# A change to a kernel

A Trainium2 kernel in Tile for eight cores. Each change is traced through the code before it is run; then its result is given, and at the end why.

## The inputs

From the reference program:

~~~python
kernel_name = 'mk_macaron_d1_jaxref_r8_67fd59'
_drawn_inputs = setup_float32
def setup_float32(seed: int=0):
    np.random.seed(seed)
    _w = jnp.asarray
    def _L0_attn_setup():
        import jax, jax.numpy as jnp
        import numpy as np
        K_FACTOR = 0.5
        key = jax.random.key(0)
        k1, k2, k3, k4 = jax.random.split(key, 4)
        B, S, H, I = (1, 256, 512, 1376)
        x = jax.random.normal(k1, (B, S, H), dtype=jnp.float32)
        w_gate = jax.random.normal(k2, (I, H), dtype=jnp.float32) * 0.02
        w_up = jax.random.normal(k3, (I, H), dtype=jnp.float32) * 0.02
        w_down = jax.random.normal(k4, (H, I), dtype=jnp.float32) * 0.02
        return {'x': x, 'w_gate': w_gate, 'w_up': w_up, 'w_down': w_down}
    _L0_attn_in = _L0_attn_setup()
    def _L0_ffn_setup():
        import jax, jax.numpy as jnp
        import numpy as np
        BATCH, SEQ, D = (2, 256, 512)
        K, TOPK, RANK = (64, 16, 16)
        ALPHA = 32.0
        SCALING = ALPHA / RANK
        key = jax.random.key(0)
        k1, k2, k3, k4 = jax.random.split(key, 4)
        x = jax.random.normal(k1, (BATCH, SEQ, D), dtype=jnp.float32)
        A = jax.random.normal(k2, (K, RANK, D), dtype=jnp.float32) * 0.02
        B = jax.random.normal(k3, (K, D, RANK), dtype=jnp.float32) * 0.02
        Wr = jax.random.normal(k4, (K, D), dtype=jnp.float32) * 0.02
        return {'x': x, 'A': A, 'B': B, 'Wr': Wr}
    _L0_ffn_in = _L0_ffn_setup()
    _d = {'L0_attn_x': _L0_attn_in['x'], 'L0_attn_w_gate': _L0_attn_in['w_gate'], 'L0_attn_w_up': _L0_attn_in['w_up'], 'L0_attn_w_down': _L0_attn_in['w_down'], 'L0_ffn_A': _L0_ffn_in['A'], 'L0_ffn_B': _L0_ffn_in['B'], 'L0_ffn_Wr': _L0_ffn_in['Wr']}
    _x0 = _d['L0_attn_x']
    _d['L0_attn_x'] = jax.random.normal(jax.random.fold_in(jax.random.key(0), 1), (8, 256, 512), dtype=_x0.dtype)
    del _x0
    return _d
def setup_float32(seed=0):
    import zlib
    import numpy as np
    out = dict(_drawn_inputs(seed))
    spreads = {}
    factors = {'L0_ffn_A': 2.862, 'L0_ffn_B': 2.707, 'L0_ffn_Wr': 3.135}
    for name, (base, spread) in spreads.items():
        noise = np.random.default_rng([zlib.crc32(name.encode()), seed]).standard_normal(out[name].shape)
        drawn = base * np.exp(spread * noise) if base else spread * noise
        out[name] = jnp.asarray(drawn.astype(out[name].dtype))
    for name, factor in factors.items():
        out[name] = (out[name] * factor).astype(out[name].dtype)
    return out
def setup_inputs():
    return {k: jnp.asarray(v).astype(jnp.bfloat16) for k, v in setup_float32(0).items()}
~~~

## The kernel

This version passes the check below.

~~~python
from contextlib import ExitStack
from concourse import mybir
from concourse.dve_ops import TENSOR_TENSOR_REDUCE_ADD_ADD
from concourse.masks import make_identity
F32 = mybir.dt.float32
BF = mybir.dt.bfloat16
I32 = mybir.dt.int32
OP = mybir.AluOpType
AF = mybir.ActivationFunctionType
ALL = ("core_a", "core_b", "hbm")
GROUPS = [list(range(8))]
N = 1376
NH = N // 2
KZERO = N // 2
ROUNDS = 8
def input_shard_spec():
    return {
        "L0_attn_x": (ALL, None, None),
        "L0_attn_w_gate": (ALL, None),
        "L0_attn_w_up": (ALL, None),
        "L0_attn_w_down": (ALL, None),
        "L0_ffn_A": (ALL, None, None),
        "L0_ffn_B": (ALL, None, None),
        "L0_ffn_Wr": (ALL, None),
    }
def kernel(tc, ins, outs):
    nc = tc.nc
    x_in, wg_in, wu_in, wd_in = (ins["L0_attn_" + n] for n in ("x", "w_gate", "w_up", "w_down"))
    a_in, b_in, wr_in = (ins["L0_ffn_" + n] for n in ("A", "B", "Wr"))
    out = outs[0]
    with (
        tc.sbuf_pool(name="w", bufs=1) as wp,
        tc.sbuf_pool(name="work", bufs=2) as sp,
        tc.sbuf_pool(name="small", bufs=4) as mp,
        tc.psum_pool(name="ps", bufs=1) as pp,
        ExitStack() as stack,
    ):
        xt = wp.tile([128, 2, 512], BF, name="xt")
        al = wp.tile([128, 512], BF, name="al")
        wrl = wp.tile([8, 512], BF, name="wrl")
        bl = wp.tile([128, 4, 8, 16], BF, name="bl")
        wgl = wp.tile([86, 2, 512], BF, name="wgl")
        wul = wp.tile([86, 2, 512], BF, name="wul")
        wdl = wp.tile([64, N], BF, name="wdl")
        nc.sync.dma_start(out=al[:], in_=a_in.rearrange("k r d -> (k r) d"))
        nc.scalar.dma_start(out=wrl[:], in_=wr_in[:, :])
        for c in range(4):
            eng = nc.scalar if c % 2 else nc.sync
            eng.dma_start(out=bl[:, c], in_=b_in[:, c * 128 : (c + 1) * 128, :].rearrange("k p r -> p k r"))
        nc.scalar.dma_start(out=xt[:], in_=x_in.rearrange("b (t p) d -> p (b t) d", p=128))
        nc.sync.dma_start(out=wgl[:], in_=wg_in.rearrange("(a p) d -> p a d", p=86))
        nc.sync.dma_start(out=wul[:], in_=wu_in.rearrange("(a p) d -> p a d", p=86))
        nc.sync.dma_start(out=wdl[:], in_=wd_in[:, :])
        ident = wp.tile([128, 128], BF, name="ident")
        make_identity(nc, ident[:])
        mhalf = wp.tile([128, 1], F32, name="mhalf")
        nc.gpsimd.memset(mhalf[:], -0.5)
        m_a = wp.tile([128, 4, 136], BF, name="m_a")
        m_b = wp.tile([128, 512], BF, name="m_b")
        m_g = wp.tile([128, 4, 172], BF, name="m_g")
        m_u = wp.tile([128, 4, 172], BF, name="m_u")
        m_d = wp.tile([128, 11, 64], BF, name="m_d")
        g_a = wp.tile([128, 8, 4, 136], BF, name="g_a")
        g_b = wp.tile([128, 8, 512], BF, name="g_b")
        g_g = wp.tile([128, 8, 4, 172], BF, name="g_g")
        g_u = wp.tile([128, 8, 4, 172], BF, name="g_u")
        g_d = wp.tile([128, 8, 11, 64], BF, name="g_d")
        every = [wp.tile([128, 8, 512], BF, name=f"every{t}") for t in range(2)]
        nc.vector.memset(m_d[:, 10, :], 0.0)
        def gather(cc, sem, dst, src, pat):
            inc = cc.remote_dma_broadcast_einops(dst, src, remote_sem=sem, repeat=pat)
            return inc
        def tr_tile():
            return pp.tile([128, 1024], BF, name="tr", bufs=2)
        cc = stack.enter_context(
            tc.collective(
                replica_groups=GROUPS,
                shared_outs=[g_a[:], g_b[:], g_g[:], g_u[:], g_d[:], every[0][:], every[1][:]],
                sems=7,
            )
        )
        if True:
            t = tr_tile()
            tv = t[:, 0:544].rearrange("p (c f) -> p c f", c=4)
            for c in range(4):
                nc.tensor.transpose(tv[:, c, 0:128], al[:, c * 128 : (c + 1) * 128], ident[:])
                nc.tensor.transpose(tv[:, c, 128:136], wrl[:, c * 128 : (c + 1) * 128], ident[:8, :8])
            nc.vector.tensor_copy(m_a[:], tv)
            incs = [gather(cc, cc.sems[0], g_a[:], m_a[:], "R p c f -> S p R c f")]
            t = tr_tile()
            for c in range(4):
                nc.tensor.transpose(
                    t[:, c * 128 : (c + 1) * 128], bl[:, c].rearrange("p k r -> p (k r)"), ident[:]
                )
            nc.scalar.copy(m_b[:], t[:, 0:512])
            incs.append(gather(cc, cc.sems[1], g_b[:], m_b[:], "R p f -> S p R f"))
            for i, (src, dst, gat) in enumerate(((wgl, m_g, g_g), (wul, m_u, g_u))):
                t = tr_tile()
                tv = t[:, 0:688].rearrange("p (c f) -> p c f", c=4)
                for c in range(4):
                    for a in range(2):
                        nc.tensor.transpose(
                            tv[:, c, a * 86 : (a + 1) * 86], src[:, a, c * 128 : (c + 1) * 128], ident[:86, :86]
                        )
                if i == 0:
                    nc.vector.tensor_copy(dst[:], tv)
                else:
                    nc.scalar.copy(dst[:], tv)
                incs.append(gather(cc, cc.sems[2 + i], gat[:], dst[:], "R p c f -> S p R c f"))
            t = tr_tile()
            tv = t[:, 0:704].rearrange("p (c f) -> p c f", c=11)
            for j in range(11):
                w = min(128, N - j * 128)
                nc.tensor.transpose(tv[:w, j, :], wdl[:, j * 128 : j * 128 + w], ident[:64, :64])
            nc.scalar.copy(m_d[:, 0:10], tv[:, 0:10])
            nc.scalar.copy(m_d[:96, 10], tv[:96, 10])
            incs.append(gather(cc, cc.sems[4], g_d[:], m_d[:], "R p c f -> S p R c f"))
            for s, inc, g in zip(cc.sems, incs, (g_a, g_b, g_g, g_u, g_d)):
                cc.wait_inc(s, inc, acquire=[g[:]])
        def layernorm_t(xin, key):
            st = mp.tile([128, 6], F32, name="st")
            mv = mp.tile([128, 2], F32, name="mv")
            nc.vector.bn_stats(st[:], xin)
            nc.vector.bn_aggr(mv[:], st[:])
            v = mp.tile([128, 1], F32, name="v")
            nc.vector.tensor_scalar(v[:], mv[:, 1:2], 1e-5, None, op0=OP.add)
            y = mp.tile([128, 1], F32, name="y")
            nc.gpsimd.tensor_tensor(y[:], v[:], mhalf[:], op=OP.pow)
            xh = sp.tile([128, 512], BF, name="xh")
            nc.vector.tensor_scalar(xh[:], xin, mv[:, 0:1], y[:], op0=OP.subtract, op1=OP.mult)
            t = tr_tile()
            for c in range(4):
                nc.tensor.transpose(t[:, c * 128 : (c + 1) * 128], xh[:, c * 128 : (c + 1) * 128], ident[:])
            xT = sp.tile([128, 4, 128], BF, name="xT")
            nc.scalar.copy(xT[:].rearrange("p c f -> p (c f)"), t[:, 0:512])
            return xT
        def experts(xin, dst):
            xT = layernorm_t(xin, "e")
            sc = pp.tile([128, 64], F32, name="sc", bufs=1)
            for c in range(4):
                nc.tensor.matmul(
                    sc[:].rearrange("p (r f) -> p r f", r=8), xT[:, c, :], g_a[:, :, c, 128:136],
                    start=c == 0, stop=c == 3,
                )
            hs = []
            for half in range(2):
                h = pp.tile([128, 512], F32, name="mm", bufs=5)
                for c in range(4):
                    nc.tensor.matmul(
                        h[:].rearrange("p (r f) -> p r f", r=4), xT[:, c, :],
                        g_a[:, 4 * half : 4 * half + 4, c, 0:128], start=c == 0, stop=c == 3,
                    )
                hs.append(h)
            m1 = mp.tile([128, 8], F32, name="m1")
            m2 = mp.tile([128, 8], F32, name="m2")
            s2 = mp.tile([128, 64], F32, name="s2")
            nc.vector.max(m1[:], sc[:])
            nc.vector.match_replace(s2[:], m1[:], sc[:], -3.0e38)
            nc.vector.max(m2[:], s2[:])
            nm = mp.tile([128, 1], F32, name="nm")
            nc.vector.tensor_scalar(nm[:], m1[:, 0:1], -1.0, None, op0=OP.mult)
            e = mp.tile([128, 64], F32, name="e")
            nc.scalar.activation(e[:], sc[:], AF.Exp, bias=nm[:])
            eg = mp.tile([128, 64], F32, name="eg")
            ssum = mp.tile([128, 1], F32, name="ssum")
            nc.vector.scalar_tensor_tensor(
                eg[:], sc[:], m2[:, 7:8], e[:], op0=OP.is_ge, op1=OP.mult, accum_out=ssum[:]
            )
            r = mp.tile([128, 1], F32, name="r")
            nc.vector.reciprocal(r[:], ssum[:])
            hg = sp.tile([128, 1024], BF, name="hg")
            for half in range(2):
                nc.vector.tensor_tensor(
                    hg[:, half * 512 : (half + 1) * 512].rearrange("p (k r) -> p k r", r=16),
                    hs[half][:].rearrange("p (k r) -> p k r", r=16),
                    eg[:, half * 32 : (half + 1) * 32].unsqueeze(2).to_broadcast([128, 32, 16]),
                    op=OP.mult,
                )
            hT = sp.tile([128, 1024], BF, name="hT")
            y = pp.tile([128, 512], F32, name="mm", bufs=5)
            for half in range(2):
                t = tr_tile()
                for j in range(4):
                    jj = half * 4 + j
                    nc.tensor.transpose(t[:, j * 128 : (j + 1) * 128], hg[:, jj * 128 : (jj + 1) * 128], ident[:])
                nc.scalar.copy(hT[:, half * 512 : (half + 1) * 512], t[:, 0:512])
                for j in range(4):
                    jj = half * 4 + j
                    nc.tensor.matmul(
                        y[:], hT[:, jj * 128 : (jj + 1) * 128], g_b[:, jj, :], start=jj == 0, stop=jj == 7
                    )
            nc.vector.scalar_tensor_tensor(dst, y[:], r[:], xin, op0=OP.mult, op1=OP.add)
        def ffn_front(xin):
            xT = layernorm_t(xin, "f")
            s = sp.tile([128, N], BF, name="s")
            a = sp.tile([128, N], BF, name="a")
            sums = mp.tile([128, 4], F32, name="sums")
            for q in range(4):
                g = pp.tile([128, 512], F32, name="mm", bufs=5)
                for c in range(4):
                    nc.tensor.matmul(
                        g[:, 0:344].rearrange("p (r f) -> p r f", r=2), xT[:, c, :],
                        g_g[:, 2 * q : 2 * q + 2, c, :], start=c == 0, stop=c == 3,
                    )
                sl = slice(q * 344, (q + 1) * 344)
                nc.scalar.activation(s[:, sl], g[:, 0:344], AF.Silu)
                nc.scalar.activation(a[:, sl], s[:, sl], AF.Abs, accum_out=sums[:, q : q + 1])
            su = sp.tile([128, N], BF, name="su")
            for q in range(4):
                u = pp.tile([128, 512], F32, name="mm", bufs=5)
                for c in range(4):
                    nc.tensor.matmul(
                        u[:, 0:344].rearrange("p (r f) -> p r f", r=2), xT[:, c, :],
                        g_u[:, 2 * q : 2 * q + 2, c, :], start=c == 0, stop=c == 3,
                    )
                sl = slice(q * 344, (q + 1) * 344)
                nc.vector.tensor_tensor(su[:, sl], u[:, 0:344], s[:, sl], op=OP.mult)
            tot = mp.tile([128, 1], F32, name="tot")
            nc.vector.reduce_sum(tot[:], sums[:], axis=mybir.AxisListType.X)
            nc.vector.tensor_scalar(tot[:], tot[:], 1.0 / N, 1e-30, op0=OP.mult, op1=OP.max)
            inv = mp.tile([128, 1], F32, name="inv")
            nc.vector.reciprocal(inv[:], tot[:])
            an = sp.tile([128, N], BF, name="an")
            nc.vector.tensor_scalar(an[:], a[:], inv[:], None, op0=OP.mult)
            w = mp.tile([128, 1], F32, name="w")
            nc.gpsimd.memset(w[:], 0.5)
            return an, su, w
        def next_pivot(eng, cond_src, bound, w):
            v = mp.tile([128, 1], F32, name="v2")
            eng.tensor_scalar(v[:], w[:], 2.0, -0.5, op0=OP.mult, op1=OP.add)
            w2 = mp.tile([128, 1], F32, name="w")
            eng.tensor_scalar(w2[:], cond_src, bound, v[:], op0=OP.is_le, op1=OP.add)
            return w2
        def round_dve(i, an, w):
            m = sp.tile([128, N], BF, name="m")
            nc.vector.tensor_scalar(m[:], an[:], 2.0 ** (i - 1), w[:], op0=OP.mult, op1=OP.is_le)
            junk = sp.tile([128, NH], BF, name="junk")
            cnt = mp.tile([128, 1], F32, name="cnt")
            nc.vector.custom_op(
                TENSOR_TENSOR_REDUCE_ADD_ADD, out=junk[:], in0=m[:, 0:NH], in1=m[:, NH:N],
                s0=0.0, s1=1.0, accum_out=cnt[:],
            )
            return next_pivot(nc.vector, cnt[:], KZERO + 0.5, w)
        def round_act(i, an, w):
            junk = sp.tile([128, N], BF, name="junk2")
            cnt = mp.tile([128, 1], F32, name="cnt2")
            nc.scalar.activation(junk[:], an[:], AF.Sign, bias=w[:], scale=-(2.0 ** (i - 1)), accum_out=cnt[:])
            return next_pivot(nc.gpsimd, cnt[:], 0.5, w)
        def ffn_back(a, su, th, xin, dst):
            p = sp.tile([128, N], BF, name="p")
            keep = sp.tile([128, N], BF, name="m")
            nc.vector.tensor_scalar(keep[:], a[:], 2.0 ** (ROUNDS - 1), th[:], op0=OP.mult, op1=OP.is_gt)
            nc.vector.tensor_tensor(p[:], keep[:], su[:], op=OP.mult)
            pT = sp.tile([128, 11 * 128], BF, name="pT")
            y = pp.tile([128, 512], F32, name="mm", bufs=5)
            for j0 in (0, 4, 8):
                js = range(j0, min(j0 + 4, 11))
                t = tr_tile()
                for j in js:
                    w = min(128, N - j * 128)
                    nc.tensor.transpose(
                        t[:w, (j - j0) * 128 : (j - j0 + 1) * 128], p[:, j * 128 : j * 128 + w], ident[:]
                    )
                if j0 < 8:
                    nc.scalar.copy(pT[:, j0 * 128 : (j0 + 4) * 128], t[:, 0:512])
                else:
                    nc.scalar.copy(pT[:, 8 * 128 : 10 * 128], t[:, 0:256])
                    nc.scalar.copy(pT[:96, 10 * 128 : 11 * 128], t[:96, 256:384])
                for j in js:
                    w = min(128, N - j * 128)
                    nc.tensor.matmul(
                        y[:].rearrange("p (r f) -> p r f", r=8), pT[:w, j * 128 : (j + 1) * 128],
                        g_d[:w, :, j, :], start=j == 0, stop=j == 10,
                    )
            nc.vector.tensor_tensor(dst, y[:], xin, op=OP.add)
        x1 = [wp.tile([128, 512], F32, name=f"x1_{t}") for t in range(2)]
        x2 = [wp.tile([128, 512], F32, name=f"x2_{t}") for t in range(2)]
        xo = [wp.tile([128, 512], BF, name=f"xo_{t}") for t in range(2)]
        for t in range(2):
            experts(xt[:, t, :], x1[t][:])
        fr = [ffn_front(x1[t][:]) for t in range(2)]
        th = [fr[t][2] for t in range(2)]
        for i in range(ROUNDS):
            th[0] = round_dve(i, fr[0][0], th[0])
            th[1] = round_act(i, fr[1][0], th[1])
        for t in range(2):
            ffn_back(fr[t][0], fr[t][1], th[t], x1[t][:], x2[t][:])
        ov = out.rearrange("r (t p) d -> t p r d", t=2)
        for t in range(2):
            experts(x2[t][:], xo[t][:])
            inc = cc.remote_dma_broadcast_einops(
                every[t][:], xo[t][:], remote_sem=cc.sems[5 + t], repeat="R p f -> S p R f"
            )
            cc.wait_inc(cc.sems[5 + t], inc, acquire=[every[t][:]])
            nc.sync.dma_start(out=ov[t], in_=every[t][:])
~~~

## The check

Each version is built for the chip and then run in the instruction-level simulator with its race detector on. The run must end, and the outputs must be finite and agree with the reference within bounds. A version can fail by a data race, a semaphore race, a deadlock, NaN or inf, wrong values, a read of memory that it has not written, or a refusal by the build. The simulator fills memory that was never written with NaN and refuses most reads of bytes that still belong to an earlier tile. Tile gives a tile its slot at its first write; tiles of one tag take their slots in the order in which the code first writes them, while other ready work may be reordered; a deadlock over slots is found when the kernel is built. The race detector takes semaphore waits and drains, with what follows from them, as order. Queue order serves between TensorE's matmuls and transposes, except in the row-tile case below; on another engine it does not order a compute instruction's write after an earlier compute instruction's read, whatever the distance. It also counts as data races, when nothing orders them, two engines on one PSUM bank and 32-partition quadrant, reads included; two matmuls from different row tiles of one tiling mode into one bank and quadrant; and two Pool instructions in which different Q7 cores both read or both write the same 16 partitions, the cores being counted from each operand's start partition. A wait on an engine's compute instruction covers its earlier compute instructions. Most reads of SBUF or PSUM bytes last written under another tensor's name are refused, padding included.

## Change 1, to the kernel above

~~~diff
--- before.py
+++ after.py
@@ -13,6 +13,7 @@
 NH = N // 2
 KZERO = N // 2
 ROUNDS = 8
+WARM = 12
 def input_shard_spec():
     return {
         "L0_attn_x": (ALL, None, None),
@@ -38,15 +39,17 @@
         xt = wp.tile([128, 2, 512], BF, name="xt")
         al = wp.tile([128, 512], BF, name="al")
         wrl = wp.tile([8, 512], BF, name="wrl")
-        bl = wp.tile([128, 4, 8, 16], BF, name="bl")
+        bl = wp.tile([128, 8, 4, 16], BF, name="bl")
         wgl = wp.tile([86, 2, 512], BF, name="wgl")
         wul = wp.tile([86, 2, 512], BF, name="wul")
         wdl = wp.tile([64, N], BF, name="wdl")
+        manual = tc.manual_schedule()
+        manual.__enter__()
+        warm = wp.tile([128, 512], BF, name="warm")
+        nc.vector.memset(warm[:], 0.0)
         nc.sync.dma_start(out=al[:], in_=a_in.rearrange("k r d -> (k r) d"))
         nc.scalar.dma_start(out=wrl[:], in_=wr_in[:, :])
-        for c in range(4):
-            eng = nc.scalar if c % 2 else nc.sync
-            eng.dma_start(out=bl[:, c], in_=b_in[:, c * 128 : (c + 1) * 128, :].rearrange("k p r -> p k r"))
+        nc.sync.dma_start(out=bl[:], in_=b_in.rearrange("k (p c) r -> p k c r", c=4))
         nc.scalar.dma_start(out=xt[:], in_=x_in.rearrange("b (t p) d -> p (b t) d", p=128))
         nc.sync.dma_start(out=wgl[:], in_=wg_in.rearrange("(a p) d -> p a d", p=86))
         nc.sync.dma_start(out=wul[:], in_=wu_in.rearrange("(a p) d -> p a d", p=86))
@@ -67,11 +70,37 @@
         g_d = wp.tile([128, 8, 11, 64], BF, name="g_d")
         every = [wp.tile([128, 8, 512], BF, name=f"every{t}") for t in range(2)]
         nc.vector.memset(m_d[:, 10, :], 0.0)
-        def gather(cc, sem, dst, src, pat):
-            inc = cc.remote_dma_broadcast_einops(dst, src, remote_sem=sem, repeat=pat)
-            return inc
+        def ln_stats(xin):
+            st = mp.tile([128, 6], F32, name="st")
+            mv = mp.tile([128, 2], F32, name="mv")
+            nc.vector.bn_stats(st[:], xin)
+            nc.vector.bn_aggr(mv[:], st[:])
+            v = mp.tile([128, 1], F32, name="v")
+            nc.vector.tensor_scalar(v[:], mv[:, 1:2], 1e-5, None, op0=OP.add)
+            return mv, v
+        def ln_rstd(v):
+            y = mp.tile([128, 1], F32, name="y")
+            nc.gpsimd.tensor_tensor(y[:], v[:], mhalf[:], op=OP.pow)
+            return y
+        def ln_apply(xin, mv, y):
+            xh = sp.tile([128, 512], BF, name="xh")
+            nc.vector.tensor_scalar(xh[:], xin, mv[:, 0:1], y[:], op0=OP.subtract, op1=OP.mult)
+            return xh
+        def ln_transpose(xh):
+            t = tr_tile()
+            for c in range(4):
+                nc.tensor.transpose(t[:, c * 128 : (c + 1) * 128], xh[:, c * 128 : (c + 1) * 128], ident[:])
+            xT = sp.tile([128, 4, 128], BF, name="xT")
+            nc.scalar.copy(xT[:].rearrange("p c f -> p (c f)"), t[:, 0:512])
+            return xT
+        def layernorm_t(xin):
+            mv, v = ln_stats(xin)
+            return ln_transpose(ln_apply(xin, mv, ln_rstd(v)))
+        def gather(k, dst, src, pat):
+            incs.append(cc.remote_dma_broadcast_einops(dst, src, remote_sem=cc.sems[k], repeat=pat))
         def tr_tile():
             return pp.tile([128, 1024], BF, name="tr", bufs=2)
+        incs = []
         cc = stack.enter_context(
             tc.collective(
                 replica_groups=GROUPS,
@@ -79,63 +108,55 @@
                 sems=7,
             )
         )
-        if True:
+        junk_ps = pp.tile([128, 512], F32, name="mm", bufs=5)
+        for k in range(WARM):
+            nc.tensor.matmul(junk_ps[:], warm[:, 0:128], warm[:], start=True, stop=True)
+        junk_sb = mp.tile([128, 1], F32, name="junk_sb")
+        nc.scalar.activation(junk_sb[:], warm[:, 0:1], AF.Exp)
+        t = tr_tile()
+        tv = t[:, 0:544].rearrange("p (c f) -> p c f", c=4)
+        for c in range(4):
+            nc.tensor.transpose(tv[:, c, 0:128], al[:, c * 128 : (c + 1) * 128], ident[:])
+            nc.tensor.transpose(tv[:, c, 128:136], wrl[:, c * 128 : (c + 1) * 128], ident[:8, :8])
+        nc.vector.tensor_copy(m_a[:], tv)
+        gather(0, g_a[:], m_a[:], "R p c f -> S p R c f")
+        t = tr_tile()
+        for c in range(4):
+            nc.tensor.transpose(t[:, c * 128 : (c + 1) * 128], bl[:, :, c, :], ident[:])
+        nc.scalar.copy(m_b[:].rearrange("q (p c) -> q c p", c=4), t[:, 0:512].rearrange("q (c p) -> q c p", c=4))
+        gather(1, g_b[:], m_b[:], "R p f -> S p R f")
+        stats = [ln_stats(xt[:, t, :]) for t in range(2)]
+        rstds = [ln_rstd(stats[t][1]) for t in range(2)]
+        tws = []
+        for i, (src, dst) in enumerate(((wgl, m_g), (wul, m_u))):
             t = tr_tile()
-            tv = t[:, 0:544].rearrange("p (c f) -> p c f", c=4)
+            tv = t[:, 0:688].rearrange("p (c f) -> p c f", c=4)
             for c in range(4):
-                nc.tensor.transpose(tv[:, c, 0:128], al[:, c * 128 : (c + 1) * 128], ident[:])
-                nc.tensor.transpose(tv[:, c, 128:136], wrl[:, c * 128 : (c + 1) * 128], ident[:8, :8])
-            nc.vector.tensor_copy(m_a[:], tv)
-            incs = [gather(cc, cc.sems[0], g_a[:], m_a[:], "R p c f -> S p R c f")]
-            t = tr_tile()
-            for c in range(4):
-                nc.tensor.transpose(
-                    t[:, c * 128 : (c + 1) * 128], bl[:, c].rearrange("p k r -> p (k r)"), ident[:]
-                )
-            nc.scalar.copy(m_b[:], t[:, 0:512])
-            incs.append(gather(cc, cc.sems[1], g_b[:], m_b[:], "R p f -> S p R f"))
-            for i, (src, dst, gat) in enumerate(((wgl, m_g, g_g), (wul, m_u, g_u))):
-                t = tr_tile()
-                tv = t[:, 0:688].rearrange("p (c f) -> p c f", c=4)
-                for c in range(4):
-                    for a in range(2):
-                        nc.tensor.transpose(
-                            tv[:, c, a * 86 : (a + 1) * 86], src[:, a, c * 128 : (c + 1) * 128], ident[:86, :86]
-                        )
-                if i == 0:
-                    nc.vector.tensor_copy(dst[:], tv)
-                else:
-                    nc.scalar.copy(dst[:], tv)
-                incs.append(gather(cc, cc.sems[2 + i], gat[:], dst[:], "R p c f -> S p R c f"))
-            t = tr_tile()
-            tv = t[:, 0:704].rearrange("p (c f) -> p c f", c=11)
-            for j in range(11):
-                w = min(128, N - j * 128)
-                nc.tensor.transpose(tv[:w, j, :], wdl[:, j * 128 : j * 128 + w], ident[:64, :64])
-            nc.scalar.copy(m_d[:, 0:10], tv[:, 0:10])
-            nc.scalar.copy(m_d[:96, 10], tv[:96, 10])
-            incs.append(gather(cc, cc.sems[4], g_d[:], m_d[:], "R p c f -> S p R c f"))
-            for s, inc, g in zip(cc.sems, incs, (g_a, g_b, g_g, g_u, g_d)):
-                cc.wait_inc(s, inc, acquire=[g[:]])
-        def layernorm_t(xin, key):
-            st = mp.tile([128, 6], F32, name="st")
-            mv = mp.tile([128, 2], F32, name="mv")
-            nc.vector.bn_stats(st[:], xin)
-            nc.vector.bn_aggr(mv[:], st[:])
-            v = mp.tile([128, 1], F32, name="v")
-            nc.vector.tensor_scalar(v[:], mv[:, 1:2], 1e-5, None, op0=OP.add)
-            y = mp.tile([128, 1], F32, name="y")
-            nc.gpsimd.tensor_tensor(y[:], v[:], mhalf[:], op=OP.pow)
-            xh = sp.tile([128, 512], BF, name="xh")
-            nc.vector.tensor_scalar(xh[:], xin, mv[:, 0:1], y[:], op0=OP.subtract, op1=OP.mult)
-            t = tr_tile()
-            for c in range(4):
-                nc.tensor.transpose(t[:, c * 128 : (c + 1) * 128], xh[:, c * 128 : (c + 1) * 128], ident[:])
-            xT = sp.tile([128, 4, 128], BF, name="xT")
-            nc.scalar.copy(xT[:].rearrange("p c f -> p (c f)"), t[:, 0:512])
-            return xT
-        def experts(xin, dst):
-            xT = layernorm_t(xin, "e")
+                for a in range(2):
+                    nc.tensor.transpose(
+                        tv[:, c, a * 86 : (a + 1) * 86], src[:, a, c * 128 : (c + 1) * 128], ident[:86, :86]
+                    )
+            tws.append(tv)
+        xhs = [ln_apply(xt[:, 0, :], stats[0][0], rstds[0])]
+        nc.vector.tensor_copy(m_g[:], tws[0])
+        gather(2, g_g[:], m_g[:], "R p c f -> S p R c f")
+        xhs.append(ln_apply(xt[:, 1, :], stats[1][0], rstds[1]))
+        nc.scalar.copy(m_u[:], tws[1])
+        gather(3, g_u[:], m_u[:], "R p c f -> S p R c f")
+        xT1 = [ln_transpose(xhs[t]) for t in range(2)]
+        t = tr_tile()
+        tv = t[:, 0:704].rearrange("p (c f) -> p c f", c=11)
+        for j in range(11):
+            w = min(128, N - j * 128)
+            nc.tensor.transpose(tv[:w, j, :], wdl[:, j * 128 : j * 128 + w], ident[:64, :64])
+        nc.vector.tensor_copy(m_d[:, 0:10], tv[:, 0:10])
+        nc.vector.tensor_copy(m_d[:96, 10], tv[:96, 10])
+        gather(4, g_d[:], m_d[:], "R p c f -> S p R c f")
+        for s, inc, g in zip(cc.sems, incs, (g_a, g_b, g_g, g_u, g_d)):
+            cc.wait_inc(s, inc, acquire=[g[:]])
+        manual.__exit__(None, None, None)
+        def experts(xin, dst, xT=None):
+            xT = xT or layernorm_t(xin)
             sc = pp.tile([128, 64], F32, name="sc", bufs=1)
             for c in range(4):
                 nc.tensor.matmul(
@@ -191,10 +212,10 @@
                     )
             nc.vector.scalar_tensor_tensor(dst, y[:], r[:], xin, op0=OP.mult, op1=OP.add)
         def ffn_front(xin):
-            xT = layernorm_t(xin, "f")
+            xT = layernorm_t(xin)
             s = sp.tile([128, N], BF, name="s")
             a = sp.tile([128, N], BF, name="a")
-            sums = mp.tile([128, 4], F32, name="sums")
+            sums = mp.tile([128, 2], F32, name="sums")
             for q in range(4):
                 g = pp.tile([128, 512], F32, name="mm", bufs=5)
                 for c in range(4):
@@ -204,7 +225,9 @@
                     )
                 sl = slice(q * 344, (q + 1) * 344)
                 nc.scalar.activation(s[:, sl], g[:, 0:344], AF.Silu)
-                nc.scalar.activation(a[:, sl], s[:, sl], AF.Abs, accum_out=sums[:, q : q + 1])
+                if q % 2:
+                    sl = slice((q - 1) * 344, (q + 1) * 344)
+                    nc.scalar.activation(a[:, sl], s[:, sl], AF.Abs, accum_out=sums[:, q // 2 : q // 2 + 1])
             su = sp.tile([128, N], BF, name="su")
             for q in range(4):
                 u = pp.tile([128, 512], F32, name="mm", bufs=5)
@@ -221,7 +244,7 @@
             inv = mp.tile([128, 1], F32, name="inv")
             nc.vector.reciprocal(inv[:], tot[:])
             an = sp.tile([128, N], BF, name="an")
-            nc.vector.tensor_scalar(an[:], a[:], inv[:], None, op0=OP.mult)
+            nc.vector.tensor_scalar(an[:], s[:], inv[:], 0.0, op0=OP.mult, op1=OP.abs_max)
             w = mp.tile([128, 1], F32, name="w")
             nc.gpsimd.memset(w[:], 0.5)
             return an, su, w
@@ -277,7 +300,7 @@
         x2 = [wp.tile([128, 512], F32, name=f"x2_{t}") for t in range(2)]
         xo = [wp.tile([128, 512], BF, name=f"xo_{t}") for t in range(2)]
         for t in range(2):
-            experts(xt[:, t, :], x1[t][:])
+            experts(xt[:, t, :], x1[t][:], xT1[t])
         fr = [ffn_front(x1[t][:]) for t in range(2)]
         th = [fr[t][2] for t in range(2)]
         for i in range(ROUNDS):
~~~

### Trace

1. Hunks in diff order.
 - `WARM = 12` is a new constant.
 - `bl` becomes `[128, 8, 4, 16]`, a manual-schedule region opens, `warm` is added, and one DMA replaces four.
 - The layer norm is split into `ln_stats`, `ln_rstd`, `ln_apply` and `ln_transpose`; `gather` now appends to `incs`.
 - The setup block is rewritten: 12 matmuls into an `mm` tile, a one-column Exp, a strided transpose of `bl`, a permuted copy into `m_b`, both layer norms of `xt` moved up, `m_d` copied by VectorE, and the region closed after the five waits.
 - `experts` takes an optional `xT`; `sums` shrinks to `[128, 2]`; Abs runs once per pair of q; `an` is made from `s` with `abs_max`.

2. Does the new `bl` still give the same `m_b`? The source `b_in.rearrange("k (p c) r -> p k c r", c=4)` has d = 4p + c, with p = 0..127. So `bl[p, k, c, r]` = B[k, 4p+c, r]. Per partition the destination is 512 contiguous elements; the source has steps 64 for p, 8192 for k, and 64 contiguous elements for (c r). The counts match: 8·4·16 = 512.
 For c = 0 the transpose reads `bl[:, :, 0, :]`, 8 runs of 16 with step 64. Output row q = 16k + r and column p hold B[k, 4p, r]. For c = 3, columns 384..511 hold B[k, 4p+3, r].
 The copy views `m_b` as `q (p c) -> q c p` and `t` as `q (c p) -> q c p`, both [128, 4, 128], so `m_b[q, 4p+c]` takes `t[q, 128c+p]`. Hence `m_b[q, d]` = B[k, d, r], as `g_b[:, jj, :]` needs.

3. Are those operands legal? The transpose input's partitions come from dim 0; its later dims, 8×16, are element steps within one row of 512, ending at 7·64 + 48 + 15 = 511. The output is unit step with an even run of 128, the case in which the Trainium skill's PSUM page says each 2-byte transpose element lands at its own address. The strided ScalarE write is to SBUF, not PSUM, so the 4-byte PSUM write rule does not apply. Whether the builder accepts a 3-D transpose input beside a 2-D output is not shown by the printed lines; the element count, 128, agrees with the output's partitions. This stays a small open risk.

4. Is the warm-up clean? `nc.vector.memset(warm[:], 0.0)` writes all 512 columns before any reader. Each matmul has K = 128, M = 128, N = 512, output 2048 bytes, one bank, with `start=True, stop=True`. All 12 write one tile from one engine and one row tile, where queue order serves. Nothing reads `junk_ps`; its slot can go free after the twelfth. `junk_sb` is [128, 1], Exp of 0 = 1, never read. PSUM totals 5 `mm` + 2 `tr` + 1 `sc` = 8 banks, unchanged.

5. Can fixed order deadlock over `tr`, which has two slots? The seven first writes are, in order: 1 for `m_a`, 2 for `m_b`, 3 for `wgl`, 4 for `wul`, 5 and 6 for the two `xT1`, 7 for `wdl`. Tile 3 needs 1 freed by the VectorE copy; 4 needs 2 freed by the ScalarE copy. Tiles 3 and 4 are both live in `tws`.
 Tile 5 needs a slot freed by the ScalarE copy into `m_u` or by `nc.vector.tensor_copy(m_g[:], tws[0])`, which on VectorE follows `xhs[0]`. That needs `rstds[0]` on Pool, after Pool's earlier issue of the gathers if they are queued there. Gather 1 needs the `m_b` copy, which needs tile 2's transposes, earlier on TensorE. No edge leads back to tile 5.
 Tile 6 needs the `m_u` copy on ScalarE, which precedes the `xT1` copies there. Tile 7 needs tile 5's ScalarE copy, which needs tile 5's transposes. All producers precede their consumers in the text, and each copy that frees a slot precedes the first write of the tile that takes it, so program order has no cycle.

6. Do the small and work tags hold? `st`, `mv`, `v` and `y` are each taken twice before release, out of 4. `xh` and `xT` are each taken twice, out of 2. The third `xT`, in `ffn_front`, waits for `experts` 0's score and h matmuls, which do not depend on `ffn_front`. The third `xh` waits for the first `ln_transpose`, already done. The lists `xT1`, `stats` and `rstds` are all filled before use.

7. Are the closures sound? `ln_transpose` calls `tr_tile`, defined before the first call; `gather` uses `incs` and `cc`, both bound before `gather(0, ...)`. The order 0, 1, 2, 3, 4 pairs `incs` with `cc.sems` as the zip expects, and sems 5 and 6 stay for the outputs. The `xT or layernorm_t(xin)` test depends on a tile being truthy; the code shows no method that makes it otherwise, and a false value would only recompute the same norm.

8. Is `m_d` fully written and ordered? The VectorE memset covers block 10 on all 128 partitions, then `m_d[:96, 10]` overwrites 96. Block 10 has w = 1376 − 1280 = 96, so PSUM rows 96..127 are not read. Blocks 0..9 have w = 128. Both VectorE writes overlap in a tracked tile, so Tile orders them, and the gather depends on all three.

9. Does a race arise on Pool or between engines? Both `ln_rstd` calls start at partition 0 on every operand, so each core keeps its own 16 partitions. `mhalf` is memset on the same partitions. The two VectorE and ScalarE evacuations of `tws` use two different tiles, hence different banks. The manual region fixes order; dependencies through tiles are still Tile's to synchronise, and no printed line turns that off.

10. Does `ffn_front` keep its values? At q = 1 the slice is 0..688 into `sums[:, 0:1]`; at q = 3 it is 688..1376 into `sums[:, 1:2]`. At q = 0 and 2 only Silu writes. Each Abs follows both of its Silu writes, which Tile tracks. `reduce_sum` reads two written columns, and tot = sum/1376, clamped at 1e-30, so `inv` is positive. `an` = max(|s·inv|, |0|) = |s|·inv, the earlier value up to no rounding change. It is a single-tensor `tensor_scalar` with two fp32 immediate or pointer scalars, SBUF to SBUF. `su` still reads `s`; two `s` slots cover both t.

11. Does closing the region while the collective stays open matter? `manual.__exit__` comes after five `wait_inc` calls, and the collective leaves with the `ExitStack`. The internals of that helper are left out; nothing printed makes the order inconsistent.

12. Weighing: no certain fault was found. The riskiest new access is the strided transpose of `bl[:, :, c, :]`, closed by the index mapping through the `m_b` rearrange; the residual doubt is a builder shape check and the manual region itself. The forecast is that the version passes.

Verdict before the run: it passes the check (chance of passing: 80 in 100).

### Result

The version was refused by the build.

~~~text
AssertionError: matmul: the stationary operand (lhsT) lowers to [[512, 128], [64, 8], [1, 16]], which must be a [K, M] pattern with exactly one free dimension (got 3 dims including the partition dim); slice or rearrange lhsT so its free dims merge (the compiler back end: "RHS AP can only have one free dimension")
~~~

## Trying a fix

The message refuses a matmul whose `lhsT` lowers to `[[512, 128], [64, 8], [1, 16]]`. That is `bl[:, :, c, :]`: 128 partitions of 512 elements, then 8 runs over k at step 64, each of 16 over r. With c between k and r in the new `bl`, k steps by 64 instead of 16, so the two free dims cannot merge. The DMA layout and the new transpose line together set it off. A repair can give each transpose 128 adjacent elements in (k r) order, whose free dims merge into one. Permuting inside the DMA would shorten its 64-element source runs to 16, so an on-chip copy into a c-major tile keeps the single DMA and the `m_b` permutation as they are. Every other printed transpose input and `lhsT` has one free dim.

~~~diff
--- before.py
+++ after.py
@@ -121,7 +121,11 @@
         nc.vector.tensor_copy(m_a[:], tv)
         gather(0, g_a[:], m_a[:], "R p c f -> S p R c f")
+        blc = wp.tile([128, 4, 8, 16], BF, name="blc")
+        nc.vector.tensor_copy(blc[:], bl[:].rearrange("p k c r -> p c k r"))
         t = tr_tile()
         for c in range(4):
-            nc.tensor.transpose(t[:, c * 128 : (c + 1) * 128], bl[:, :, c, :], ident[:])
+            nc.tensor.transpose(
+                t[:, c * 128 : (c + 1) * 128], blc[:, c].rearrange("p k r -> p (k r)"), ident[:]
+            )
         nc.scalar.copy(m_b[:].rearrange("q (p c) -> q c p", c=4), t[:, 0:512].rearrange("q (c p) -> q c p", c=4))
         gather(1, g_b[:], m_b[:], "R p f -> S p R f")
~~~

`blc[:, c]` is 8 runs of 16 at step 16, which merge into one free dim of 128, the form the original kernel used. The values stay B[k, 4p+c, r]. The copy costs 1 KiB per partition and one VectorE instruction, which waits only for the `bl` load, so no cycle arises. What remains is what the early refusal hid: the manual region ending inside the open collective, the truth test on a tile, and `abs_max`. Chance of passing: 80 in 100.

The patched version stopped with an error in the simulator.

~~~text
concourse.bass_interp.WorkerFailure: Worker process crashed during simulation: 1 (exit code 1), 2 (exit code 1), 4 (exit code 1), 5 (exit code 1), 6 (exit code 1), 8 (exit code 1)
Worker 1 raised NotImplementedError: DVE TensorScalarPtr wait:S[DVE_88]>=49 out=[dt.bfloat16@an_453_set:[[1376, 128], [1, 1376]]] in=[dt.bfloat16@s_394_set:[[1376, 128], [1, 1376]], dt.float32@inv_451_set:[[1, 128], [1, 1]], 0] op0=AluOpType.mult reverse0=False op1=AluOpType.abs_max reverse1=False apply_transpose=False is_tensor_scalar_addr=False is_scalar_tensor_tensor=False is_tensor_tensor_scan=False negate_second_output=False  update:S[DVE_88]++1 layer=timed_kernel: abs_max has no VectorE implementation on trn2 (neuron-cc rejects it); use GpSimd
(The other workers' errors are in this exception's `raised`, and on stderr.)
~~~

### A second try, on top of the first

The first fault is gone: the build accepts the `blc` transposes, and the simulator now reaches an instruction that the refusal hid. Worker 1 stops on a `TensorScalarPtr` on DVE with out `an_453_set`, in `s_394_set` and `inv_451_set`, immediate 0, `op0` mult and `op1` abs_max. It says that abs_max has no VectorE implementation on trn2. This is the `an` line of `ffn_front`, where the change replaced `a[:]`, `None` by `s[:]`, `0.0` and `abs_max`. A repair needs |s|·inv without that op. The paired Abs calls already write |s| into all of `a`, columns 0..687 and 688..1375, before `reduce_sum` can finish, so multiplying `a` by `inv` suffices. The message suggests GpSimd, but that moves 1376 columns to Pool. The op occurs nowhere else.

~~~diff
--- before.py
+++ after.py
@@ -249,5 +249,5 @@
             nc.vector.reciprocal(inv[:], tot[:])
             an = sp.tile([128, N], BF, name="an")
-            nc.vector.tensor_scalar(an[:], s[:], inv[:], 0.0, op0=OP.mult, op1=OP.abs_max)
+            nc.vector.tensor_scalar(an[:], a[:], inv[:], None, op0=OP.mult)
             w = mp.tile([128, 1], F32, name="w")
             nc.gpsimd.memset(w[:], 0.5)
~~~

The restored line passed in the original kernel, and it adds no wait on new data, since `inv` already depends on both Abs calls. Abs of a bf16 value is exact, so `an` keeps its values. The wider Abs slices and the two-column `sums` stay. Every operation left is one the original used in kind. The later rounds and the output broadcasts have yet to be seen under the race detector; that is the remaining risk. Chance of passing: 88 in 100.

The patched version passed the check.

The run confirms that both repairs together pass; the patched version was not run on a chip. The patch cures both faults. It gives up `an` read from `s`, and adds a VectorE copy between the `bl` load and its transposes. The first forecast says that this copy "waits only for the `bl` load". In the manual order it also follows the VectorE `m_a` copy, which needs `al` and `wrl`; still no cycle. GpSimd for `abs_max` was not tried.

## Why change 1 failed

Two free dims of more than one element each merge only when the outer step equals the inner step times the inner count, and the build's message gives the rule that a stationary operand may have just one. Before the change, `bl[:, c].rearrange("p k r -> p (k r)")` met it, with c outside k and r.

The second fault is an op limit: on trn2 VectorE has no `abs_max`, and neuron-cc rejects it, as the simulator's message states. Before the change, ScalarE's Abs did that work and VectorE did only the multiplication.

On a chip. The build refuses this version, so no program exists and nothing reaches a chip.

The trace in hindsight. Step 3 went wrong. It described the operand correctly as "its later dims, 8×16, are element steps within one row of 512", yet it called the point "a small open risk" because "the element count, 128, agrees with the output's partitions". It left the builder's acceptance open but leaned on the count; which matmul operand the data becomes, and whether its two free dims merge, was not asked. The TensorE page of the Trainium skill gives `out = in.T @ identity`, and a matmul as `lhsT.T @ rhs`, so the transposed data is the stationary operand. The removed line's `rearrange("p k r -> p (k r)")` displayed a single free dim that the new line lacks.

Step 12 weighs this wrongly: it calls the strided transpose "closed by the index mapping", but that mapping settles only the values. It keeps "a builder shape check" as residual doubt, yet forecasts that the version passes.

Step 10 is the second miss. It worked out the value of `an` and the kinds of scalar, but never asked whether VectorE has `abs_max`, and the second run stopped on that instruction. Its arithmetic, and that of step 2, which `blc` keeps, agree with the run that passed.

To carry over. When a relayout of a tile changes what a TensorE transpose reads, or what a matmul takes as `lhsT`, write out the step and count of each free dim of that stationary operand (in a transpose, the data), and check that they merge into one (outer step equals inner step times inner count). When a change brings in an ALU op that the kernel did not use before, list it as a separate open question for the engine that runs it.
